# A change to a kernel

A Trainium2 kernel in raw Bass. Each change is traced through the code before it is run; then its result is given, and at the end why.

## The inputs

From the reference program:

~~~python
kernel_name = 'mk_vit_tower_d1_tok_img768_r4_e442e7'
~~~

The reference program's inputs, by name, type and shape:

~~~text
x: float32 [64, 3, 224, 224]
L0_tok_W: float32 [192, 768]
L0_tok_b: float32 [192]
L0_attn_qkv_w: float32 [576, 192]
L0_attn_qkv_b: float32 [576]
L0_attn_ln_g: float32 [192]
L0_attn_ln_b: float32 [192]
L0_ffn_W1: float32 [8, 768, 192]
L0_ffn_b1: float32 [8, 768]
L0_ffn_W2: float32 [8, 192, 768]
L0_ffn_b2: float32 [8, 192]
L0_ffn_Wr1: float32 [192, 192]
L0_ffn_br1: float32 [192]
L0_ffn_Wr2: float32 [8, 192]
L0_ffn_br2: float32 [8]
~~~

## The kernel

This version passes the check below. Parts that the changes do not touch are left out, as marked.

~~~python
from contextlib import ExitStack
import concourse.bass as bass
from concourse import mybir
F32 = mybir.dt.float32
F16 = mybir.dt.float16
BF16 = mybir.dt.bfloat16
U32 = mybir.dt.uint32
I32 = mybir.dt.int32
U16 = mybir.dt.uint16
ALU = mybir.AluOpType
ACT = mybir.ActivationFunctionType
AX = mybir.AxisListType
P = 128
IMAGES = 64
TOKENS = 196
DIM = 192
HI = DIM - P
# ... lines 18 to 20 left out
HEAD_DIM = 16
# ... lines 22 to 39 left out
W_SCALE = 2.0 ** 10
# ... lines 41 to 46 left out
EXPERTS = 8
HIDDEN = 768
FCH = HIDDEN // P
# ... lines 50 to 54 left out
TJ = T // P
# ... lines 56 to 59 left out
TAIL = 8
ROW = XROW + 16
PART = HIDDEN // 2
# ... lines 63 to 69 stand in the diff
MID = 4
MID_PS = 3
RING = 8
SELECT = EXPERTS
# ... lines 74 to 78 left out
HOT = 3
GATE_BLOCKS = 3
def wait(eng, sem, value):
    if not isinstance(value, int) or value > 0:
        eng.wait_ge(sem, value)
# ... lines 84 to 94 left out
        self.before = body + (k // STEPS) // 2
# ... lines 96 to 101 left out
        self.before = body + k // 2
class Router:
    def __init__(self, nc, ctx):
        def sb(name, shape, dt=F32):
            return ctx.enter_context(nc.sbuf_tensor(name, shape, dt))
# ... lines 107 to 114 left out
        self.before = sb("before", [P, P], BF16)
# ... lines 116 to 129 left out
def attention_phase(nc, x_t, w_tok, w_qk_a, w_qk_b, w_v_a, w_v_b, b_tok, b_qk, b_v, ln_cols, row_consts, ident_in,
# ... lines 131 to 133 left out
    with ctx:
        def sb(name, shape, dt=F32):
            return ctx.enter_context(nc.sbuf_tensor(name, shape, dt))
        def ps(name, shape, dt=F32):
            return ctx.enter_context(nc.psum_tensor(name, shape, dt))
        def sem(name):
            return ctx.enter_context(nc.semaphore(name))
# ... lines 141 to 198 left out
        blank = sb("blank", [P, ROW], U16)
# ... lines 200 to 205 left out
        rstd_n = sb("rstd_n", [HALF, TILES])
        shift_n = sb("shift_n", [HALF, TILES])
        xn_n = sb("xn_n", [HALF, TILES, DIM])
        row = [sb(f"row{i}", [HALF, TILES, XROW], F16) for i in range(2)]
        stage = [sb(f"stage{i}", [P, PART]) for i in range(3)]
        stage_2 = sb("stage_2", [P, W2_COLS])
        pack = sb("pack", [P, PACK - BIAS_COLS], BF16)
        wr1_stage = [sb(f"wr1_stage{i}", [P, DIM]) for i in range(3)]
        b1_rows = sb("b1_rows", [EXPERTS * FCH, P])
# ... lines 215 to 222 stand in the diff
        m_bank = ps("m_bank", [P, 512])
        p_bank = [ps(f"p_bank{i}", [P, 512]) for i in range(2)]
        back_tr = m_bank[0:HALF, 0:2 * P].rearrange("p (u h d) -> p u h d", u=2, h=HG)
        max_tr = m_bank[:, 2 * P:512].bitcast(F16).rearrange("p (u n) -> p u n", u=2)
        W1_PACK = pack[:, 0:W1_COLS].bitcast(F16).rearrange("p (b f) -> p b f", b=5)
# ... lines 228 to 230 left out
        consts_set = sem("consts_set")
# ... lines 232 to 291 left out
        w_hi_ready = sem("w_hi_ready")
# ... lines 293 to 296 left out
        bias_zeroed = sem("bias_zeroed")
        bias_stored = sem("bias_stored")
        SMALL = [(wr1_stage[0][:], wr1_a), (wr1_stage[1][0:HI], wr1_b), (wr1_stage[1][HI:P], wr1_a[0:HI]),
                 (wr1_stage[2][0:HI], wr1_a[HI:P]), (wr1_stage[2][HI:P], wr1_b), (router.br1[:], br1),
# ... lines 301 to 307 stand in the diff
            for hh in range(HG):
                at = which * HI + hh * HEAD_DIM
                LOADS.append((bqk[at:at + HEAD_DIM], b_qk[hh * ROWS:hh * ROWS + HEAD_DIM]))
# ... lines 311 to 321 left out
        SCALES = 4
        CONSTS = SCALES + 12 + 3 + 12
        block = ctx.enter_context(nc.Block())
        @block.sync
        def _(sp):
# ... lines 327 to 332 left out
            def store_parts(pr, low):
                if pr.there:
                    sp.wait_ge((plain_hi_ready, plain_lo_ready)[low], pr.u + 1)
                    sp.wait_ge((tilde_hi_ready, tilde_lo_ready)[low], pr.u + 1)
                    sp.dma_start(stack_parts[low], (qk_hi, qk_lo)[low][:].rearrange("p r b n -> p (r b n)")
                                 ).then_inc(parts_stored[low], 16)
            def stack(pr, low, g):
                if pr.there:
                    sp.wait_ge(parts_stored[low], 16 * (pr.u + 1))
# ... lines 342 to 346 left out
            def rows(dram, pr):
                return dram[bass.ds(pr.u, 1)].rearrange("o c p e -> p (o c) e")
            def store_h(pr):
                if pr.there:
                    sp.wait_ge(h_ready, 2 * pr.u + 2)
                    sp.dma_start(rows(total_rows, pr), h_buf[:]).then_inc(h_stored, 16)
            def load_h(pr):
                if pr.there:
                    sp.wait_ge(h_stored, 16 * (pr.u + 1))
                    sp.dma_start(h_in[:], rows(total_rows, pr)).then_inc(h_loaded, 16)
            def store_y(pr):
                if pr.there:
                    sp.wait_ge(y_ready, pr.u + 1)
                    sp.dma_start(rows(total_rows, pr), att[pr.q][:]).then_inc(y_stored[pr.q], 16)
            def store_rows(pr):
                if pr.there:
                    sp.wait_ge(row_lo_ready, pr.u + 1)
                    sp.dma_start(rows(split_rows, pr), row[pr.q][:]).then_inc(row_stored[pr.q], 16)
            def load_part(body, which):
# ... lines 366 to 369 left out
                for dst, src in (((stage[0][:], part(w1_a, 0, P)), (stage[1][0:HI], part(w1_b, 0, HI)),
                                  (stage[1][HI:P], part(w1_a, 0, HI))),
                                 ((stage[2][0:HI], part(w1_a, HI, P)), (stage[2][HI:P], part(w1_b, HI, P)),
                                  (stage_2[:], w2.rearrange("p e (t c) n -> p (e t) (c n)", t=2)[:, bass.ds(body, 1)]
                                   .rearrange("p o n -> p (o n)"))))[which]:
                    sp.dma_start(dst, src).then_inc(stage_in, 16)
            def store_part(body):
                sp.wait_ge(part_ready, 3 * body + 3)
                out = packed[bass.ds(body, 1)].rearrange("o p n -> (o p) n")
                sp.dma_start(out[:, 0:4 * PART], pack[:, 0:4 * PART]).then_inc(pack_stored, 16)
                sp.dma_start(out[0:HI, 4 * PART:W1_COLS], pack[0:HI, 4 * PART:W1_COLS]).then_inc(pack_stored, 16)
                sp.dma_start(out[:, W1_COLS:PACK - BIAS_COLS], pack[:, W1_COLS:]).then_inc(pack_stored, 16)
            def load_small(half):
                few = len(SMALL) // 2
                for dst, src in (SMALL[:few], SMALL[few:])[half]:
                    sp.dma_start(dst, src).then_inc(small_in, 16)
                if half:
                    sp.dma_start(b1_rows[:], b1).then_inc(bias_in, 16)
                    sp.dma_start(b2_rows[:], b2[0:EXPERTS]).then_inc(bias_in, 16)
            def blank_memory(n):
                if n == 0:
                    sp.wait_ge(setup_n, 1)
                if n < EXPERTS:
# ... lines 393 to 415 stand in the diff
                    sp.dma_start(wtok[:], w_tok).then_inc(wtok_in, 16)
                    load_x(Pair(0, 0, 0))
# ... lines 418 to 422 left out
                    for low in range(2):
                        store_parts(Pair(0, 0, 0), low)
                    for g in range(GROUPS):
                        for low in range(2):
                            stack(Pair(0, 0, 0), low, g)
# ... lines 428 to 474 left out
        def _(pe):
# ... lines 476 to 502 left out
            def transpose_xn(pr, n):
                if pr.there:
# ... lines 505 to 507 left out
                    for c in range(TILES):
                        last = nc.tensor.transpose(bank[:, c * HALF:(c + 1) * HALF], xn[:, c, n, :],
# ... lines 510 to 524 left out
            def project_v(pr, im, tiles):
# ... lines 526 to 532 left out
                if pr.there:
                    for c in tiles:
# ... lines 535 to 541 left out
                        last = nc.tensor.matmul(out, x_b[:, tokens], wv_bl[:], start=False, stop=True)
                    if c == 1:
                        last.then_inc(p_ready[im], 1)
            def transpose_back(st):
                if st.there:
# ... lines 547 to 549 left out
                    for u in range(2):
                        last = nc.tensor.transpose(m_bank[0:HALF, u * P:(u + 1) * P],
# ... lines 552 to 556 left out
            def scores(st, heads):
                if st.there:
# ... lines 559 to 561 left out
                    for hh in heads:
                        head = HG * st.group + hh
                        wait(pe, max_ready, HG * st.s + hh - 1)
                        for u in range(2):
                            last = nc.tensor.matmul(s_bank[hh % 2][0:HALF, u, 0:TOKENS],
# ... lines 567 to 570 left out
            def scores_less_max(st, heads):
                if st.there:
                    if heads[0] == 0:
                        pe.wait_ge(max_rows_ready, st.s + 1)
                    for hh in heads:
                        head = HG * st.group + hh
                        wait(pe, probs_ready, HG * st.s + hh - 1)
                        for v in range(2):
                            out = t_bank[hh % 2][0:HALF, v, 0:TOKENS]
                            last = nc.tensor.matmul(out, k_stack[st.q][:, head, head_cols(st, v)],
                                                    q_stack[st.q][:, head, head_cols(st)], start=True, stop=True)
                        last.then_inc(t_ready, 1)
            def mix(st):
                if st.there:
# ... lines 585 to 588 left out
                    for v in range(2):
                        for hh in range(HG):
                            last = nc.tensor.matmul(o_bank[32 * hh:32 * hh + 32, 0:TOKENS],
# ... lines 592 to 594 left out
            def transpose_max(st):
                if st.there:
                    pe.wait_ge(max_parts_ready, st.s + 1)
                    wait(pe, att_ready, st.s - 2)
                    for u in range(2):
                        last = nc.tensor.transpose(max_tr[:, u, 0:HALF], max_parts[st.odd][:, u, :],
# ... lines 601 to 664 left out
        def _(dve):
# ... lines 666 to 684 left out
            for i in range(2):
                nc.vector.memset(v_buf[i][:, :, :, HEAD_DIM:HEAD_DIM + 1], 1.0).then_inc(consts_set, 1)
            dve.wait_ge(weights_in, 16 * len(LOADS))
            nc.vector.tensor_scalar(bqk_scaled[0:HI], bqk[0:HI, 0:GROUPS], plain_scale[0:HI, 0:1], None, ALU.mult
                                    ).then_inc(consts_set, 1)
            nc.vector.tensor_copy(bqk_scaled[HI:P], bqk[HI:P, GROUPS:2 * GROUPS]).then_inc(consts_set, 1)
            nc.vector.tensor_copy(ident16[:], ident[:]).then_inc(consts_set, 1)
# ... lines 692 to 695 left out
            for whole, high in ((wqk_a, wqk_ah), (wqk_b, wqk_bh)):
                for which in range(2):
                    nc.vector.tensor_copy(blocks(high[:])[:, which], single(whole[:])[:, which]).then_inc(consts_set, 1)
            nc.vector.tensor_copy(wv_ah[:], wv_a[:]).then_inc(consts_set, 1)
            nc.vector.tensor_copy(wv_bh[:], wv_b[:]).then_inc(consts_set, 1)
            dve.wait_ge(consts_set, CONSTS - 6)
            for whole, high, low, n in ((wqk_a, wqk_ah, wqk_al, P), (wqk_b, wqk_bh, wqk_bl, HI)):
                for which in range(2):
                    nc.vector.tensor_tensor(blocks(low[0:n])[:, which], single(whole[0:n])[:, which],
                                            blocks(high[0:n])[:, which], ALU.subtract).then_inc(consts_set, 1)
            nc.vector.tensor_tensor(wv_al[:], wv_a[:], wv_ah[:], ALU.subtract).then_inc(consts_set, 1)
            nc.vector.tensor_tensor(wv_bl[0:HI], wv_b[0:HI], wv_bh[0:HI], ALU.subtract).then_inc(consts_set, 1)
            def set_up_rows():
                nc.vector.memset(blank[:], 0).then_inc(setup_n, 1)
# ... lines 710 to 712 left out
            def prepare_router():
                nc.vector.memset(router.wr1[:], 0.0).then_inc(wr1_split, 1)
                nc.vector.memset(router.wr2[1][HI:P], 0.0).then_inc(wr1_split, 1)
                dve.wait_ge(small_in, 16 * len(SMALL))
                dve.wait_ge(wr1_split, 2)
                for i in range(3):
                    nc.vector.tensor_scalar(router.wr1[:, i, 0:DIM], wr1_stage[i][:], W_SCALE, None, ALU.mult
# ... lines 720 to 723 left out
                nc.vector.scalar_tensor_tensor(router.wr1[:, 3, 0:DIM], wr1_stage[0][:], W_SCALE,
                                               router.wr1[:, 0, 0:DIM], ALU.mult, ALU.subtract).then_inc(wr1_split, 1)
                nc.vector.scalar_tensor_tensor(router.wr1[0:HI, 4, 0:DIM], wr1_stage[1][0:HI], W_SCALE,
                                               router.wr1[0:HI, 1, 0:DIM], ALU.mult, ALU.subtract
                                               ).then_inc(wr1_split, 1)
                nc.vector.tensor_copy(router.carry[:], router.first_slot[:]).then_inc(wr1_split, 1)
            def split_biases():
                def op(ins, n):
# ... lines 732 to 746 stand in the diff
                                               ALU.subtract).then_inc(part_ready, 1)
                nc.vector.scalar_tensor_tensor(W1_PACK[0:HI, 4], stage[1][0:HI], W_SCALE, W1_PACK[0:HI, 1], ALU.mult,
                                               ALU.subtract).then_inc(part_ready, 1)
# ... lines 750 to 788 left out
            def take_h(pr, half):
                if pr.there:
                    dve.wait_ge(p_ready[half], patch_uses(pr.u, half))
# ... lines 792 to 911 left out
        def _(act):
            def high_patches(pr, tile):
                if pr.there:
# ... lines 915 to 918 left out
                    cols = slice(tile * HALF, (tile + 1) * HALF)
# ... lines 920 to 951 left out
            def copy_max_rows(st):
                if st.there:
# ... lines 954 to 956 left out
                    cols = slice(st.image * TOKENS, (st.image + 1) * TOKENS)
# ... lines 958 to 966 left out
            def split_high(pr):
                if pr.there:
# ... lines 969 to 971 left out
                    nc.scalar.copy(x_b[:], xt_b[:]).then_inc(x_high, 1)
# ... lines 973 to 983 left out
            def take_high_plain(pr):
                if pr.there:
# ... lines 986 to 989 left out
                    nc.scalar.copy(qk_hi[:, 0], padded[:, :, 1:TOKENS + 1]).then_inc(plain_hi_ready, 1)
# ... lines 991 to 1006 left out
            def high_rows(pr):
                if pr.there:
                    act.wait_ge(xn_n_ready, TILES * (pr.u + 1))
                    wait(act, row_stored[pr.q], 16 * pr.before)
                    nc.scalar.copy(row[pr.q][:, :, 0:DIM], xn_n[:]).then_inc(row_hi_ready, 1)
            def high_part(body, which):
                if which == 0:
                    act.wait_ge(stage_in, 16 * 6 * body + 16 * 6)
                    wait(act, pack_stored, 16 * 3 * body)
                    for i in range(3):
                        nc.scalar.activation(W1_PACK[:, i], stage[i][:], ACT.Identity, scale=W_SCALE
                                             ).then_inc(w_hi_ready, 1)
                else:
                    nc.scalar.copy(pack[:, W1_COLS:W1_COLS + W2_COLS], stage_2[:]).then_inc(w_hi_ready, 1)
            def fill_pipeline():
                for u in range(2):
                    pr = Pair(0, 0, u)
                    take_xt_b(pr)
                    split_high(pr)
# ... lines 1026 to 1064 left out
        def _(pool):
# ... lines 1066 to 1076 left out
            def layernorm(pr):
                if pr.there:
                    pool.wait_ge(h_ready, 2 * (pr.u + 1))
                    nc.gpsimd.tensor_tensor(centred[:], h_buf[:], meanvar[:, :, 0:1].to_broadcast([HALF, TILES, DIM]),
                                            ALU.subtract).then_inc(centred_ready, 1)
# ... lines 1082 to 1088 left out
            def split_patches(pr, tiles):
                if pr.there:
                    for tile in tiles:
                        cols = slice(tile * HALF, (tile + 1) * HALF)
                        pool.wait_ge(x_hi_ready, TILES * pr.u + tile + 1)
                        nc.gpsimd.tensor_tensor(x_lo[:, :, cols], x_buf[pr.q][:, :, cols], x_hi[:, :, cols],
                                                ALU.subtract).then_inc(x_lo_ready[tile // 2], 1)
# ... lines 1096 to 1101 left out
            def sum_rows(pr):
                if pr.there:
                    pool.wait_ge(att_ready, (pr.u + 1) * STEPS)
                    pool.wait_ge(h_loaded, 16 * (pr.u + 1))
                    nc.gpsimd.tensor_tensor(att[pr.q][:], att[pr.q][:], h_in[:], ALU.add).then_inc(y_ready, 1)
            def inverse_deviation_n(pr):
                if pr.there:
                    pool.wait_ge(meanvar_n_ready, TILES * (pr.u + 1))
                    nc.gpsimd.tensor_tensor(var_n[:], meanvar_n[:, :, 1], eps_n[:], ALU.add).then_inc(var_n_ready, 1)
# ... lines 1111 to 1117 left out
            def low_rows(pr):
                if pr.there:
                    pool.wait_ge(row_hi_ready, pr.u + 1)
                    wait(pool, row_stored[pr.q], 16 * pr.before)
                    nc.gpsimd.tensor_tensor(row[pr.q][:, :, DIM:XROW], xn_n[:], row[pr.q][:, :, 0:DIM], ALU.subtract
                                            ).then_inc(row_lo_ready, 1)
            def low_part(body):
                pool.wait_ge(w_hi_ready, 4 * body + 4)
                nc.gpsimd.tensor_tensor(pack[:, W1_COLS + W2_COLS:], stage_2[:], pack[:, W1_COLS:W1_COLS + W2_COLS],
                                        ALU.subtract).then_inc(part_ready, 1)
            def step(body, kk):
                k = kk % STEPS
                if kk == -FILL:
                    first, second = Pair(0, 0, 0), Pair(0, 0, 1)
                    split_patches(first, (0, 1, 2, 3))
                    split_patches(second, (0, 1))
                    pool.wait_ge(consts_set, CONSTS)
# ... lines 1135 to 1168 left out
def expert_phase(nc, packed, slots, total_rows, split_rows, router):
    ctx = ExitStack()
    with ctx:
        def sb(name, shape, dt=F32):
            return ctx.enter_context(nc.sbuf_tensor(name, shape, dt))
        def ps(name, shape, dt=F32):
# ... lines 1175 to 1181 stand in the diff
        rh = [sb(f"rh{i}", [P, 2, GT]) for i in range(2)]
        score = sb("score", [P, GTILES, EXPERTS])
        top = sb("top", [P, GTILES, 8])
# ... lines 1185 to 1246 left out
        above = sb("above", [P, REST, TJ])
        below = sb("below", [P, REST, TJ])
        valid = sb("valid", [P, REST, TJ])
        keep = sb("keep", [P, REST, TJ], I32)
        unused = sb("unused", [P, REST, TJ])
        instead = sb("instead", [P, REST, TJ], I32)
        wst = [sb(f"wst{i}", [P, 2, PACK], BF16) for i in range(DEEP)]
        xT = [sb(f"xT{i}", [P, 3, T], F16) for i in range(DEEP)]
        xe = [sb(f"xe{i}", [HI + 3, T], F16) for i in range(DEEP)]
        tail = [sb(f"tail{i}", [P, TJ, TAIL], U16) for i in range(DEEP)]
        gate_m = sb("gate_m", [P, TJ])
        gate_sum = sb("gate_sum", [P, TJ])
        gate = [sb(f"gate{i}", [P, TJ]) for i in range(2)]
        kept = sb("kept", [P, TJ], I32)
        dest = [sb(f"dest{i}", [P, TJ], I32) for i in range(2)]
# ... lines 1262 to 1267 stand in the diff
        r_bank = ps("r_bank", [P, 2, GT])
        small_bank = ps("small_bank", [P, 512])
# ... lines 1270 to 1272 left out
        consts_set = sem("consts_set2")
# ... lines 1274 to 1290 left out
        w_in = [sem(f"w_in{i}") for i in range(DEEP)]
        xT_in = [sem(f"xT_in{i}") for i in range(DEEP)]
        tail_in = [sem(f"tail_in{i}") for i in range(DEEP)]
# ... lines 1294 to 1296 left out
        mh_ready = sem("mh_ready")
        ml_ready = sem("ml_ready")
# ... lines 1299 to 1309 stand in the diff
        PICK = 10
        TILES_KNOWN = 25
# ... lines 1312 to 1320 left out
        def tile_there(i):
            return 0 <= i < NT
        block = ctx.enter_context(nc.Block())
        @block.sync
        def _(sp):
# ... lines 1326 to 1331 left out
            def load_tile(i):
                q = i % DEEP
# ... lines 1334 to 1336 left out
                    sp.wait_ge(plan, TILES_KNOWN)
                e = sp.value_load(expert_i[0:1, i:i + 1], min_val=0, max_val=EXPERTS - 1)
# ... lines 1339 to 1344 stand in the diff
                    for g in range(SELECT - 1):
                        sp.wait_ge(sent[g], SENT)
                last = i + SELECT - 1
                if last < FGROUPS:
                    sp.wait_ge(sent[last % RING], SENT * (last // RING + 1))
                sp.dma_start_transpose(xT[q][:].bitcast(U16), slots[bass.ds(at, T), 0:XROW]).then_inc(xT_in[q], 16)
                wait(sp, gate_step, gate_steps(i - DEEP + 1))
                wait(sp, added, 16 * TJ * (i - DEEP + 1))
                sp.dma_start(tail[q][:], slots[bass.ds(at, T), XROW:XROW + TAIL].rearrange("(j p) c -> p j c", p=P)
# ... lines 1354 to 1356 left out
            for it in range(ITERATIONS):
                load_rows(it + AHEAD)
                if tile_there(it - SELECT):
                    load_tile(it - SELECT)
            sp.wait_ge(added, 16 * TJ * NT)
        @block.tensor
        def _(pe):
            def transpose_rows(g):
                if group_there(g):
                    pe.wait_ge(rows_in[g % RING], 16 * (g // RING + 1))
                    wait(pe, xt_ready, g)
                    for b in range(3):
                        for j in range(GTILES):
                            last = nc.tensor.transpose(x_bank[:, b, j * P:(j + 1) * P],
                                                       row[g % RING][:, j, b * P:(b + 1) * P], router.ident16[:])
                    last.then_inc(xt_ps_ready, 1)
            def router_hidden(g):
                if group_there(g):
                    pe.wait_ge(xt_ready, g + 1)
                    wait(pe, rh_ready, 2 * g)
                    for n in range(2):
                        for b, x in enumerate((0, 1, 2, 0, 1)):
                            last = nc.tensor.matmul(r_bank[:, n, :], router.wr1[:, b, n * P:(n + 1) * P],
                                                    xt[g % 2][:, x, :], start=(b == 0), stop=(b == 4))
                    last.then_inc(r1_ready, 1)
            def router_scores(g):
                if group_there(g):
# ... lines 1384 to 1386 left out
                    for j in range(GTILES):
                        cols = slice(j * P, (j + 1) * P)
                        nc.tensor.matmul(score_ps[:, j, :], rh[g % 2][:, 0, cols], router.wr2[0][:], start=True,
                                         stop=False)
                        last = nc.tensor.matmul(score_ps[:, j, :], rh[g % 2][:, 1, cols], router.wr2[1][:], start=False,
                                                stop=True)
                    last.then_inc(score_ps_ready, 1)
# ... lines 1394 to 1404 left out
            def list_others(e):
                if 0 <= e < EXPERTS:
                    pe.wait_ge(placed, PLACE * FGROUPS)
                    pe.wait_ge(hot_ready, e + 1)
                    for b in range(SPARE_TILES):
                        last = nc.tensor.matmul(spare_ps[:, e, :], hot[e % HOT][:, b, :], listed[:, b, e, :],
                                                start=(b == 0), stop=(b == SPARE_TILES - 1))
                    last.then_inc(spares_ready, 1)
            def hidden(n):
                i, c = n // FCH, n % FCH
                q = i % DEEP
                if c == 0:
                    pe.wait_ge(w_in[q], 16 * (i // DEEP + 1))
                    pe.wait_ge(xT_in[q], 16 * (i // DEEP + 1))
                wait(pe, ml_ready, n - MID_PS + 1)
                o = mid_bank[n % MID_PS][:]
                def w(b, k=P):
                    at = b * PART + (c % PCHUNKS) * P
                    return wst[q][0:k, c // PCHUNKS, at:at + P].bitcast(F16)
# ... lines 1424 to 1429 left out
                nc.tensor.matmul(o, w(4, HI + 3), xe[q][:], start=False, stop=True).then_inc(mid_ready, 1)
            def project(n):
# ... lines 1432 to 1455 stand in the diff
                router_hidden(it)
                count(it - 1)
# ... lines 1458 to 1460 left out
            pe.wait_ge(consts_set, CONSTS)
            for it in range(COMPUTE, ITERATIONS + 1):
                for c in range(FCH):
                    n = FCH * (it - COMPUTE) + c
                    if 0 <= n < FCH * NT:
# ... lines 1466 to 1474 left out
                    list_others(FCH * (it - FULL - SELECT) + c - LAG)
                    if 0 <= n - LAG < FCH * NT:
                        project(n - LAG)
        @block.vector
# ... lines 1479 to 1492 stand in the diff
                    dve.wait_ge(score_ps_ready, g + 1)
                    nc.vector.tensor_tensor(score[:], score_ps, router.br2[:], ALU.add).then_inc(routed, 1)
# ... lines 1495 to 1499 left out
                    nc.vector.tensor_tensor(gap[q][:], top[:, :, 1], top[:, :, 0], ALU.subtract).then_inc(routed, 1)
# ... lines 1501 to 1509 left out
                    nc.vector.tensor_tensor(onehot[q][:], ids[:].unsqueeze(1).unsqueeze(1).to_broadcast(shape),
                                            top_id[:].unsqueeze(3).to_broadcast(shape), ALU.is_equal).then_inc(routed, 1)
# ... lines 1512 to 1712 left out
            def take_low_mid(n):
                dve.wait_ge(mh_ready, n + 1)
                wait(dve, used, n - MID + 1)
                nc.vector.scalar_tensor_tensor(ml[n % MID][:], mid_bank[n % MID_PS][:], 0.0, mh[n % MID][:],
                                               ALU.max, ALU.subtract).then_inc(ml_ready, 1)
            def tile_gates(i):
                q = i % 2
                words = tail[i % DEEP][:].rearrange("p j c -> p (j c)").bitcast(F32).rearrange("p (j c) -> p j c", j=TJ)
                token = tail[i % DEEP][:].rearrange("p j c -> p (j c)").bitcast(I32).rearrange("p (j c) -> p j c", j=TJ)
                base = gate_steps(i)
                dve.wait_ge(tail_in[i % DEEP], 16 * (i // DEEP + 1))
# ... lines 1724 to 1727 left out
                if i >= FULL:
# ... lines 1729 to 1731 left out
                    wait(dve, added, 16 * TJ * (i - 1))
                    nc.vector.tensor_tensor(dest[q][:], kept[:], instead[:, i - FULL, :], ALU.bitwise_or
                                            ).then_inc(gate_step, 1)
                    nc.vector.tensor_tensor(gate_sum[:], gate_m[:], words[:, :, 3], ALU.add).then_inc(gate_step, 1)
                    dve.wait_ge(gate_step, base + 4)
                    nc.vector.tensor_tensor(gate[q][:], gate_sum[:], valid[:, i - FULL, :], ALU.mult
                                            ).then_inc(gate_step, 1)
                else:
                    dve.wait_ge(gate_step, base + 1)
# ... lines 1741 to 1752 stand in the diff
                    if tile_there(i):
                        take_low_mid(FCH * i + c)
                    if c == 0:
                        gates(it - 1)
                    elif c == 1:
                        if tile_there(i - 1):
                            evict(i - 1)
# ... lines 1760 to 1764 left out
                    elif c == 4:
                        if tile_there(i):
# ... lines 1767 to 1777 left out
        def _(act):
            def take_xt(g):
                if group_there(g):
                    act.wait_ge(xt_ps_ready, g + 1)
                    wait(act, r1_ready, g - 1)
                    nc.scalar.copy(xt[g % 2][:], x_bank).then_inc(xt_ready, 1)
            def router_relu(g):
                if group_there(g):
                    act.wait_ge(r1_ready, g + 1)
                    wait(act, score_ps_ready, g - 1)
                    for n in range(2):
                        nc.scalar.activation(rh[g % 2][:, n, :], r_bank[:, n, :], ACT.Relu, bias=router.br1[:, n:n + 1],
                                             scale=1.0 / W_SCALE).then_inc(rh_ready, 1)
# ... lines 1791 to 1796 left out
            def copy_edge(i):
                if tile_there(i):
                    q = i % DEEP
                    act.wait_ge(xT_in[q], 16 * (i // DEEP + 1))
                    wait(act, used, FCH * (i - DEEP + 1))
                    nc.scalar.copy(xe[q][0:HI, :], xT[q][0:HI, 1, :]).then_inc(xe_ready, 1)
            def take_high_mid(n):
# ... lines 1804 to 1817 stand in the diff
                router_relu(it)
                if it + 1 < COMPUTE:
                    take_xt(it + 1)
            act.wait_ge(consts_set, CONSTS)
            copy_edge(0)
            for it in range(COMPUTE, ITERATIONS + 1):
                i = it - COMPUTE
                for c in range(FCH):
                    if tile_there(i):
                        take_high_mid(FCH * i + c)
# ... lines 1828 to 1840 stand in the diff
                           allow_small_or_imprecise_dtypes=True).then_inc(masks_set, 1)
            nc.gpsimd.iota(row_no[:], [[P, TJ]], base=0, channel_multiplier=1,
# ... lines 1843 to 1854 left out
            def send(g):
                if group_there(g):
# ... lines 1857 to 1859 left out
                    for j in range(GTILES):
                        for k in range(2):
                            nc.gpsimd.indirect_dma_start(
                                out=slots,
                                out_offset=bass.IndirectOffsetOnAxis(ap=spot[g % RING][:, j, k:k + 1], axis=0),
                                in_=row[g % RING][:, j, :].bitcast(U16), in_offset=None).then_inc(sent[g % RING], 16)
            def add_rows(i):
                if tile_there(i):
                    q = i % 2
                    token = tail[i % DEEP][:].rearrange("p j c -> p (j c)").bitcast(U32).rearrange(
                        "p (j c) -> p j c", j=TJ)
                    pool.wait_ge(evicted, TJ * (i + 1))
                    pool.wait_ge(gate_step, gate_steps(i + 1))
                    wait(pool, added, 16 * TJ * i)
                    for j in range(TJ):
                        to = token[:, j, 0:1] if i < FULL else dest[q][:, j:j + 1].bitcast(U32)
                        nc.gpsimd.indirect_dma_start(
                            out=total_rows, out_offset=bass.IndirectOffsetOnAxis(ap=to, axis=0),
                            in_=y_out[q][:, j, :], in_offset=None, compute_op=ALU.add).then_inc(added, 16)
            for it in range(ITERATIONS + 1):
                number_tokens(it)
                add_rows(it - COMPUTE - 1)
                send(it - 1)
def build(nc, x_t, w_tok, w_qk_a, w_qk_b, w_v_a, w_v_b, b_tok, b_qk, b_v, ln_cols, row_consts, ident, w1_a, w1_b, w2, b1,
          wr1_a, wr1_b, br1, wr2_a, wr2_b, br2, b2, expert_ids, out):
    packed = nc.dram_tensor("packed", (2 * EXPERTS, P, PACK), BF16).ap()
    slots = nc.dram_tensor("slots", (EXPERTS * CAP, ROW), U16).ap()
    stack_parts = nc.dram_tensor("stack_parts", (2, P, 2 * BLOCKS * COLS), F16).ap()
    split = nc.dram_tensor("split_rows", (ROWS_ALL, XROW), F16).ap()
    def by_pair(rows):
        return rows.rearrange("(u c p) e -> u c p e", c=TILES, p=HALF)
    with ExitStack() as ctx:
        router = Router(nc, ctx)
        attention_phase(nc, x_t, w_tok, w_qk_a, w_qk_b, w_v_a, w_v_b, b_tok, b_qk, b_v, ln_cols, row_consts, ident,
                        w1_a, w1_b, w2, b1, wr1_a, wr1_b, br1, wr2_a, wr2_b, br2, b2, expert_ids, packed, slots,
                        stack_parts, by_pair(out), by_pair(split), router)
        expert_phase(nc, packed, slots, out, split.rearrange("(g t) e -> g t e", t=GT), router)
def layout(x, L0_tok_W, L0_tok_b, L0_attn_qkv_w, L0_attn_qkv_b, L0_attn_ln_g, L0_attn_ln_b, L0_ffn_W1, L0_ffn_b1,
# ... lines 1898 to 1908 left out
    row_consts = np.zeros((P, 2 + HG), np.float32)
# ... lines 1910 to 1951 left out
~~~

## The check

Each version is built for the chip and then run in the instruction-level simulator with its race detector on. The run must end, and the outputs must be finite and agree with the reference within bounds. A version can fail by a data race, a semaphore race, a deadlock, NaN or inf, wrong values, a read of memory that it has not written, or a refusal by the build. The simulator fills memory that was never written with NaN and refuses most reads of bytes that still belong to an earlier tile. The race detector takes semaphore waits and drains, with what follows from them, as order. Queue order serves between TensorE's matmuls and transposes, except in the row-tile case below; on another engine it does not order a compute instruction's write after an earlier compute instruction's read, whatever the distance. It also counts as data races, when nothing orders them, two engines on one PSUM bank and 32-partition quadrant, reads included; two matmuls from different row tiles of one tiling mode into one bank and quadrant; and two Pool instructions in which different Q7 cores both read or both write the same 16 partitions, the cores being counted from each operand's start partition. A wait on an engine's compute instruction covers its earlier compute instructions. Most reads of SBUF or PSUM bytes last written under another tensor's name are refused, padding included.

## Change 1, to the kernel above

~~~diff
--- before.py
+++ after.py
@@ -63,7 +63,7 @@
 PCHUNKS = FCH // 2
 W1_COLS = 5 * PART
 W2_COLS = PCHUNKS * DIM
-BIAS_COLS = DIM // 2
+BIAS_COLS = DIM
 PACK = W1_COLS + 2 * W2_COLS + BIAS_COLS
 LAG = 2
 DEEP = 3
@@ -215,8 +215,7 @@
         b1_rest = [sb(f"b1_rest{i}", [EXPERTS * FCH, P]) for i in range(3)]
         b1_split = sb("b1_split", [EXPERTS * FCH, 3, P], F16)
         b2_rows = sb("b2_rows", [EXPERTS, DIM])
-        b2_rest = [sb(f"b2_rest{i}", [EXPERTS, DIM]) for i in range(3)]
-        b2_split = sb("b2_split", [EXPERTS, 3, DIM], BF16)
+        b2_scaled = sb("b2_scaled", [EXPERTS, DIM])
         s_bank = [ps(f"s_bank{i}", [P, 2, 256]) for i in range(2)]
         t_bank = [ps(f"t_bank{i}", [P, 2, 256]) for i in range(2)]
         o_bank = ps("o_bank", [P, 512])
@@ -301,7 +300,7 @@
                  (router.wr2[0][:], wr2_a), (router.wr2[1][0:HI], wr2_b), (router.br2[:], br2),
                  (router.ids[:], expert_ids)]
         WR1_OPS = 9
-        BIAS_OPS = 12
+        BIAS_OPS = 7
         LOADS = [(wqk_a[:], w_qk_a), (wqk_b[:], w_qk_b), (wv_a[:], w_v_a), (wv_b[:], w_v_b), (btok[:], b_tok),
                  (bv[:], b_v), (lnc[:], ln_cols), (rowc[:], row_consts), (ident[:], ident_in)]
         for which in range(2):
@@ -393,23 +392,21 @@
                     sp.dma_start(slots[n * CAP:n * CAP + T].rearrange("(p j) c -> p j c", p=P),
                                  blank[:].unsqueeze(1).to_broadcast([P, TJ, ROW])).then_inc(blanked, 16)
                 elif n == EXPERTS:
-                    zeros = blank[:, 0:BIAS_COLS].bitcast(BF16).unsqueeze(1).to_broadcast([P, 2 * EXPERTS, BIAS_COLS])
-                    sp.dma_start(packed[:, :, PACK - BIAS_COLS:].rearrange("h p n -> p h n"), zeros
-                                 ).then_inc(bias_zeroed, 16)
-                elif n == EXPERTS + 1:
                     zeros = blank[HI:P, 0:PART].bitcast(BF16).unsqueeze(1).to_broadcast([P - HI, 2 * EXPERTS, PART])
                     sp.dma_start(packed[:, HI:P, 4 * PART:W1_COLS].rearrange("h p n -> p h n"), zeros
                                  ).then_inc(bias_zeroed, 16)
             def store_biases():
                 sp.wait_ge(bias_split, BIAS_OPS)
-                sp.wait_ge(bias_zeroed, 32)
+                sp.wait_ge(bias_zeroed, 16)
                 for h in range(2 * EXPERTS):
                     sp.dma_start(packed[h, HI:HI + 3, 4 * PART:W1_COLS].bitcast(F16)
                                  .rearrange("r (c f) -> c r f", c=PCHUNKS),
                                  b1_split[PCHUNKS * h:PCHUNKS * (h + 1)]).then_inc(bias_stored, 16)
                 for t in range(2):
-                    sp.dma_start(packed.rearrange("(e t) p n -> e t p n", t=2)[:, t, 0:3, PACK - BIAS_COLS:],
-                                 b2_split[:, :, t * BIAS_COLS:(t + 1) * BIAS_COLS]).then_inc(bias_stored, 16)
+                    half = DIM // 2
+                    sp.dma_start(packed.rearrange("(e t) p n -> e t p n", t=2)[:, t, :, PACK - BIAS_COLS:].bitcast(F32),
+                                 b2_scaled[:, t * half:(t + 1) * half].unsqueeze(1).to_broadcast([EXPERTS, P, half])
+                                 ).then_inc(bias_stored, 16)
             def step(body, kk):
                 k = kk % STEPS
                 if kk == -FILL:
@@ -732,15 +729,13 @@
                     ins.then_inc(bias_split, 1)
                     dve.wait_ge(bias_split, n)
                 dve.wait_ge(bias_in, 32)
-                n = 0
-                for rows, rest, split in ((b1_rows, b1_rest, b1_split), (b2_rows, b2_rest, b2_split)):
-                    op(nc.vector.tensor_scalar(rest[0][:], rows[:], W_SCALE, None, ALU.mult), n + 1)
-                    op(nc.vector.tensor_copy(split[:, 0], rest[0][:]), n + 2)
-                    op(nc.vector.tensor_tensor(rest[1][:], rest[0][:], split[:, 0], ALU.subtract), n + 3)
-                    op(nc.vector.tensor_copy(split[:, 1], rest[1][:]), n + 4)
-                    op(nc.vector.tensor_tensor(rest[2][:], rest[1][:], split[:, 1], ALU.subtract), n + 5)
-                    op(nc.vector.tensor_copy(split[:, 2], rest[2][:]), n + 6)
-                    n += 6
+                op(nc.vector.tensor_scalar(b1_rest[0][:], b1_rows[:], W_SCALE, None, ALU.mult), 1)
+                op(nc.vector.tensor_copy(b1_split[:, 0], b1_rest[0][:]), 2)
+                op(nc.vector.tensor_tensor(b1_rest[1][:], b1_rest[0][:], b1_split[:, 0], ALU.subtract), 3)
+                op(nc.vector.tensor_copy(b1_split[:, 1], b1_rest[1][:]), 4)
+                op(nc.vector.tensor_tensor(b1_rest[2][:], b1_rest[1][:], b1_split[:, 1], ALU.subtract), 5)
+                op(nc.vector.tensor_copy(b1_split[:, 2], b1_rest[2][:]), 6)
+                op(nc.vector.tensor_scalar(b2_scaled[:], b2_rows[:], W_SCALE, None, ALU.mult), 7)
             def low_part(body):
                 dve.wait_ge(w_hi_ready, 4 * body + 3)
                 nc.vector.scalar_tensor_tensor(W1_PACK[:, 3], stage[0][:], W_SCALE, W1_PACK[:, 0], ALU.mult,
@@ -1175,7 +1170,6 @@
             return ctx.enter_context(nc.psum_tensor(name, shape, dt))
         def sem(name):
             return ctx.enter_context(nc.semaphore(name))
-        three = sb("three", [P, P], BF16)
         ids, first_slot, carry = router.ids, router.first_slot, router.carry
         row = [sb(f"row_r{i}", [P, GTILES, ROW], F16) for i in range(RING)]
         xt = [sb(f"xt2{i}", [P, 3, GT], F16) for i in range(2)]
@@ -1262,6 +1256,7 @@
         mh = [sb(f"mh{i}", [P, T], BF16) for i in range(MID)]
         ml = [sb(f"ml{i}", [P, T], BF16) for i in range(MID)]
         y_out = [sb(f"y_out{i}", [P, TJ, DIM]) for i in range(2)]
+        gated_b2 = sb("gated_b2", [P, TJ, DIM])
         mid_bank = [ps(f"mid_bank{i}", [P, 512]) for i in range(MID_PS)]
         y_bank = [ps(f"y_bank{i}", [P, 2, 256]) for i in range(2)]
         x_bank = ps("x_bank", [P, 512]).bitcast(F16)[:, 0:3 * GT].rearrange("p (b n) -> p b n", b=3)
@@ -1299,11 +1294,13 @@
         used = sem("used")
         evicted = sem("evicted")
         added = sem("added")
+        bias_gated = sem("bias_gated")
+        y_half = sem("y_half")
         number_ready = sem("number_ready")
         listed_ready = sem("listed_ready")
         hot_ready = sem("hot_ready")
         spares_ready = sem("spares_ready")
-        CONSTS = 5
+        CONSTS = DEEP
         ROUTE = 10
         GATES = 4
         PLACE = 5
@@ -1339,6 +1336,7 @@
                 at = sp.value_load(base_i[0:1, i:i + 1], min_val=0, max_val=EXPERTS * CAP - T)
                 wait(sp, used, FCH * (i - DEEP + 1))
                 wait(sp, xe_ready, i - DEEP + 1)
+                wait(sp, bias_gated, i - DEEP + 1)
                 sp.dma_start(wst[q][:], packed.rearrange("(e t) p n -> e t p n", t=2)[bass.ds(e, 1)]
                              .rearrange("o t p n -> p (o t) n")).then_inc(w_in[q], 16)
                 if i == 0:
@@ -1432,24 +1430,21 @@
                 i, c = n // FCH, n % FCH
                 q = i % DEEP
                 pe.wait_ge(ml_ready, n + 1)
-                if c == 0:
-                    wait(pe, evicted, TJ * i)
                 at = W1_COLS + (c % PCHUNKS) * DIM
                 high = wst[q][:, c // PCHUNKS, at:at + DIM]
                 low = wst[q][:, c // PCHUNKS, W2_COLS + at:W2_COLS + at + DIM]
                 for j in range(TJ):
                     cols = slice(j * P, (j + 1) * P)
                     o = y_bank[j // 2][:, j % 2, 0:DIM]
+                    if c == 0 and j % 2 == 0:
+                        wait(pe, evicted, TJ * (i - 1) + j + 2)
                     nc.tensor.matmul(o, mh[n % MID][:, cols], high, start=(c == 0 and j % 2 == 0), stop=False,
                                      skip_group_check=True)
                     nc.tensor.matmul(o, mh[n % MID][:, cols], low, start=False, stop=False, skip_group_check=True)
-                    last = nc.tensor.matmul(o, ml[n % MID][:, cols], high, start=False, stop=False,
+                    last = nc.tensor.matmul(o, ml[n % MID][:, cols], high, start=False, stop=(c == FCH - 1),
                                             skip_group_check=True)
-                if c == FCH - 1:
-                    for j in range(TJ):
-                        last = nc.tensor.matmul(y_bank[j // 2][:, j % 2, 0:DIM], three[:],
-                                                wst[q][:, :, PACK - BIAS_COLS:], start=False, stop=True,
-                                                skip_group_check=True)
+                    if c == FCH - 1 and j == 1:
+                        last.then_inc(y_half, 1)
                 last.then_inc(used, 1)
             transpose_rows(0)
             for it in range(COMPUTE):
@@ -1479,14 +1474,11 @@
         def _(dve):
             for s in range(RING):
                 nc.vector.memset(row[s][:, :, XROW:ROW], 0.0).then_inc(rows_set, 1)
-            nc.vector.memset(three[:], 0.0).then_inc(consts_set, 1)
             for i in range(DEEP):
                 nc.vector.memset(xe[i][HI:HI + 3, :], 1.0).then_inc(consts_set, 1)
             for s in range(4):
                 nc.vector.memset(scan[s][:, 0:4], 0.0)
             nc.vector.tensor_copy(taken[:], first_slot[:])
-            dve.wait_ge(consts_set, 4)
-            nc.vector.memset(three[0:3, :], 1.0).then_inc(consts_set, 1)
             def route(g):
                 if group_there(g):
                     q = g % 2
@@ -1741,12 +1733,17 @@
                     nc.vector.tensor_tensor(gate[q][:], gate_m[:], words[:, :, 3], ALU.add).then_inc(gate_step, 1)
             def evict(i):
                 q = i % 2
-                dve.wait_ge(used, FCH * (i + 1))
+                dve.wait_ge(bias_gated, i + 1)
                 dve.wait_ge(gate_step, gate_steps(i + 1))
                 wait(dve, added, 16 * TJ * (i - 1))
-                for j in (2, 3):
-                    nc.vector.tensor_scalar(y_out[q][:, j, :], y_bank[j // 2][:, j % 2, 0:DIM], gate[q][:, j:j + 1],
-                                            None, ALU.mult).then_inc(evicted, 1)
+                for j in range(TJ):
+                    if j == 0:
+                        dve.wait_ge(y_half, i + 1)
+                    elif j == 2:
+                        dve.wait_ge(used, FCH * (i + 1))
+                    nc.vector.scalar_tensor_tensor(y_out[q][:, j, :], y_bank[j // 2][:, j % 2, 0:DIM],
+                                                   gate[q][:, j:j + 1], gated_b2[:, j, :], ALU.mult, ALU.add
+                                                   ).then_inc(evicted, 1)
             for it in range(ITERATIONS + 1):
                 i = it - COMPUTE
                 for c in range(FCH):
@@ -1804,14 +1801,15 @@
                 act.wait_ge(mid_ready, n + 1)
                 wait(act, used, n - MID + 1)
                 nc.scalar.activation(mh[n % MID][:], mid_bank[n % MID_PS][:], ACT.Relu).then_inc(mh_ready, 1)
-            def evict(i):
+            def gate_bias(i):
                 q = i % 2
-                act.wait_ge(used, FCH * (i + 1))
                 act.wait_ge(gate_step, gate_steps(i + 1))
-                wait(act, added, 16 * TJ * (i - 1))
-                for j in (0, 1):
-                    nc.scalar.mul(y_out[q][:, j, :], y_bank[j // 2][:, j % 2, 0:DIM], gate[q][:, j:j + 1]
-                                  ).then_inc(evicted, 1)
+                wait(act, evicted, TJ * i)
+                b2_row = wst[i % DEEP][:, :, PACK - BIAS_COLS:].bitcast(F32)
+                for j in range(TJ):
+                    last = nc.scalar.mul(gated_b2[:, j, :].rearrange("p (t n) -> p t n", t=2), b2_row,
+                                         gate[q][:, j:j + 1])
+                last.then_inc(bias_gated, 1)
             take_xt(0)
             for it in range(COMPUTE):
                 gap_exponentials(it - 1)
@@ -1828,13 +1826,12 @@
                     if c == 0:
                         gap_exponentials(it - 1)
                         take_xt(it)
-                    elif c == 1:
-                        if tile_there(i - 1):
-                            evict(i - 1)
                     elif c == 2:
                         router_relu(it)
                     elif c == 5:
                         copy_edge(i + 1)
+                        if tile_there(i):
+                            gate_bias(i)
         @block.gpsimd
         def _(pool):
             nc.gpsimd.iota(tile_no[:], [[1, REST]], base=0, channel_multiplier=0,
~~~

### Trace

1. The diff, in order.
   - `BIAS_COLS` goes from 96 to 192, so `PACK` grows by 96 bf16 columns. This touches `packed` and `wst`.
   - `b2_rest` and `b2_split` give way to `b2_scaled` [8, 192] fp32.
   - `BIAS_OPS` goes from 12 to 7.
   - `blank_memory` loses the DMA that zeroed the bias columns, and `bias_zeroed` is waited at 16.
   - `store_biases` writes b2 in fp32, replicated over 128 rows.
   - `split_biases` keeps six b1 ops and one b2 op.
   - Expert phase: `three` goes; `gated_b2`, `bias_gated` and `y_half` arrive; `CONSTS` becomes `DEEP` = 3.
   - `load_tile` also waits on `bias_gated`.
   - `project` waits per bank, drops the bias matmuls and raises `y_half`.
   - The Vector preamble loses the memsets of `three` and one wait.
   - `evict` runs wholly on Vector; Scalar runs `gate_bias` at c == 5.

2. Layout. With FCH = 6 and PCHUNKS = 3, PART = 384, W1_COLS = 1920 and W2_COLS = 576. PACK = 1920 + 1152 + 192 = 3264. `PACK - BIAS_COLS` stays 3072, so `pack` and `store_part` are unmoved. The view `[:, t, :, 3072:].bitcast(F32)` is [8, 128, 96]. Its row step of 3264 and its start of 3072 are even, so every fp32 element is aligned. The source is [8, 128, 96] with a step of 0 on the middle dim; the Trainium skill's DMA page lets a source repeat, and partitions come from dim 0. There are 8 × 128 runs on 8 engines, far below 65,535. The shapes close.

3. Is every byte of the bias columns written before the load of `wst`? The two DMAs (t = 0, 1) cover all 8 experts, 128 rows and 192 bf16 columns, so the removed zeroing has nothing left to cover. Rows 64 to 127 of `4 * PART:W1_COLS` are still zeroed by the one DMA at n == EXPERTS, which gives 16, the waited value. Rows 64 to 66 are then overwritten after that wait. `bias_stored` still receives 16 + 2 DMAs of 16 each, so a final count need not change. Whether a left-out line waits on `bias_zeroed` again is not shown.

4. `split_biases`: op n increments and then waits n, for n = 1..7. Op 7 reads `b2_rows` after `bias_in` 32 and writes `b2_scaled`; `store_biases` waits 7. Closed.

5. Scale. Before, three bf16 parts of W_SCALE * b2 were summed into PSUM and multiplied by the gate. Now y = PSUM * gate + (W_SCALE * b2) * gate. It is the same expression, with the bias now in fp32. Half t holds columns 96t..96t+95, and `gated_b2` views (t n) the same way. Values agree.

6. Preamble. `CONSTS` = 3 equals the three memsets of `xe`; PE and Scalar wait 3 before using `xe`. The removed last memset also came after the `scan` memsets and the copy into `taken`, so 5 used to cover them. Does anything lose cover? `consts_set` at 3 no longer covers those writes. On Vector, `route` increments `routed` after them, and a wait on that covers earlier Vector instructions; its waits lie in left-out lines, between dependent steps such as `score` to `top`. `scan` and `taken` serve later placing, and no printed reader depended on the 5. Nothing printed breaks.

7. `project`, tile 0: c == 0 waits evicted at -2 and 0, both skipped. Tile 1: j = 0 waits 4*0 + 2 = 2, j = 2 waits 4. Tile i: 4(i-1)+2, then 4i. Bank `y_bank[0]` holds j = 0, 1, and Vector evicts in order 0, 1, 2, 3, so 4(i-1)+2 means bank 0 of tile i-1 is read out; 4i means bank 1 too. All increments now come from one engine, so no different increment can meet the intermediate value.

8. `y_half` sits on the last matmul of j == 1 at c == 5; `used` sits on that of j == 3, a different instruction. Matmuls complete in program order, so `y_half` = i+1 covers j = 0 and 1. Vector then reads bank 0 while PE writes bank 1: separate banks, no collision. For j = 2 Vector waits `used` 6(i+1). PE on tile i+1 may fill bank 0 while Vector reads bank 1, again separate.

9. Accumulation bits: start at c == 0 with j even clears the whole bank, and j odd then overwrites on clear bits. This start comes only after the bank's eviction. The new stop flag has no hardware effect per the Trainium skill's PSUM page. Closed.

10. `gate_bias(i)` reads `wst[i % DEEP]` with no wait on `w_in`. Is the read ordered? At c == 5 Scalar has already run `take_high_mid(6i+5)`, which waits `mid_ready` 6i+6. That increment comes from a PE matmul behind `pe.wait_ge(w_in[q], ...)`. The order follows. The reverse: `load_tile(i)` waits `bias_gated` i-2, so tile i-3, the slot's last user, has been read; the increment on the fourth mul covers the first three.

11. `gated_b2` has one buffer. `gate_bias(i)` waits evicted 4i, so evict(i-1) has read it; evict(i) waits `bias_gated` i+1. First tile: the wait is 0 and is skipped. Write and read alternate. `gate[q]`: Scalar's read for i is ordered before `tile_gates(i+2)` by evict(i)'s wait on `bias_gated`. Vector's own read in evict(i) is ordered by evict(i+1)'s wait on `used` 6(i+2), since PE in tile i+1 waited evicted 4(i+1). `y_out[q]` still waits `added` 64(i-1), and `add_rows` waits evicted 4(i+1).

12. Can these waits form a cycle? In iteration i Vector runs `take_low_mid` for c = 0..5, evict(i-1) at c == 1 and, as its place suggests, the gates at c == 4 (that call is left out). Evict(i-1) needs `gate_bias(i-1)` from Scalar's c == 5 of the previous iteration, and PE's project(6i-1), issued at c == 1 after hidden(6i+1). hidden(6i+1) needs `ml_ready` 6i-1, already given. project(6i) at c == 2 needs evict(i-1); ml for it came at c == 0. `gate_bias(i)` needs evict(i-1) and the gates of i, both before Vector's iteration i+1. Even gates at c == 5 would do, as `take_high_mid(6i+5)` precedes. Ahead of it `copy_edge(i+1)` needs load_tile(i+1), which needs `bias_gated` i-1, `used` 6(i-1) and `added` for tiles to i-2: all earlier. Last trip i = NT: evict(NT-1) runs, and `gate_bias` is skipped by `tile_there`. No cycle.

13. Operands. `scalar_tensor_tensor` has one PSUM tensor input, one SBUF input and an SBUF pointer scalar, all starting at partition 0. Scalar's mul takes fp32 [128, 2, 96] with a step of 1632 words and a [P, 1] scale. `wst` is read under its own name. The widening `bitcast(F32)` on a three-dim view is new in the printed lines; `tail` was flattened first there, so whether the builder takes a strided one is unseen, though the last dim is contiguous and even.

14. Space: the expert phase grows by 1152 (`wst`) + 3072 (`gated_b2`) - 256 = 3968 bytes per partition. The total cannot be formed because many tensors are left out.

15. Weighing: no printed line leads to a fault. The riskiest new access is Scalar's read of `wst` without `w_in`; it is closed by `act.wait_ge(mid_ready, n + 1)` on one side and `wait(sp, bias_gated, i - DEEP + 1)` on the other. What remains is builder refusal of the bitcast or of space, and unseen waits. The forecast is a pass.

Verdict before the run: it passes the check (chance of passing: 82 in 100).

### Result

The version produced NaN or inf.

~~~text
NonfiniteError: packed has 256 nan elements, 0.030637254901960783%
~~~

## Trying a fix

The message reports 256 NaN elements in `packed`; 256 at 0.0306% makes the view 835584 = 2 * 128 * 3264 elements, one expert's load of `wst`. `store_biases` now puts fp32 words in the last `BIAS_COLS` columns, but that load still moves them as BF16. The low half of an fp32 word can have the bf16 NaN pattern although the word is finite. Rows are copies, so two such words among the 192 give 2 * 128 = 256. The `.bitcast(F32)` store of `b2_scaled` set this off; the F16 weights cannot, because finite F16 bits are never a bf16 NaN. A repair can load the bias as F32, so that its finiteness is still examined. Splitting the load does that and keeps the fp32 bias; `w_in` must then be waited at 32 per tile.

~~~diff
--- before.py
+++ after.py
@@ -1338,5 +1338,11 @@
                 wait(sp, xe_ready, i - DEEP + 1)
                 wait(sp, bias_gated, i - DEEP + 1)
-                sp.dma_start(wst[q][:], packed.rearrange("(e t) p n -> e t p n", t=2)[bass.ds(e, 1)]
+                body_cols = packed[:, :, 0:PACK - BIAS_COLS]
+                bias_cols = packed[:, :, PACK - BIAS_COLS:].bitcast(F32)
+                sp.dma_start(wst[q][:, :, 0:PACK - BIAS_COLS],
+                             body_cols.rearrange("(e t) p n -> e t p n", t=2)[bass.ds(e, 1)]
+                             .rearrange("o t p n -> p (o t) n")).then_inc(w_in[q], 16)
+                sp.dma_start(wst[q][:, :, PACK - BIAS_COLS:].bitcast(F32),
+                             bias_cols.rearrange("(e t) p n -> e t p n", t=2)[bass.ds(e, 1)]
                              .rearrange("o t p n -> p (o t) n")).then_inc(w_in[q], 16)
                 if i == 0:
@@ -1413,5 +1419,5 @@
                 q = i % DEEP
                 if c == 0:
-                    pe.wait_ge(w_in[q], 16 * (i // DEEP + 1))
+                    pe.wait_ge(w_in[q], 32 * (i // DEEP + 1))
                     pe.wait_ge(xT_in[q], 16 * (i // DEEP + 1))
                 wait(pe, ml_ready, n - MID_PS + 1)
~~~

The two loads cover the same bytes, and each reads them as a dtype under which they are finite. Both follow the waits on `used` and `bias_gated`, and the PE wait at 32 covers both before `mid_ready` lets Scalar read the bias. The bitcast comes before the register-held slice, so its step counts fp32 elements. Risks are a left-out wait on `w_in`, and a later fault that the early stop hid; neither shows in print. Chance of passing: 83 in 100.

The patched version passed the check.

The run confirms that loading the bias columns as F32, with `w_in` counted to 32, passes the check; nothing was run on a chip. It tests both hunks together. The same bits reach the same bytes as before, so this quiets the check rather than alters the data, though the bias is still examined as fp32. It gives up the single load per tile: a second DMA moves runs of 384 bytes.

## Why change 1 failed

The rule comes from the message: data that a DMA moves under a float dtype must be finite in that dtype. Before the change the values protected these lines, since `b2_split` held true bf16 parts.

On a chip, a copy with equal dtypes is a memcpy by the Trainium skill's DMA page, and Scalar reads the words as F32, so only the checker objects. That is not run.

The trace in hindsight. Steps 2 and 5 stopped short. Step 2 closed on "every fp32 element is aligned" and "The shapes close"; step 5 said the bias is "now in fp32" and "Values agree". Neither asked what the load of `wst` sees under the dtype printed in `nc.dram_tensor("packed", (2 * EXPERTS, P, PACK), BF16)`.

The printed code was enough to raise the question, though b2's values are not printed and the checker's rule is known only from the message. If b2 is drawn in full fp32, 8 × 192 = 1536 scaled values have arbitrary low halves, of which about one in 256 has an all-ones bf16 exponent, so some six non-finite elements before replication are to be expected.

Step 13 came near with "The widening `bitcast(F32)` on a three-dim view is new", but doubted the builder's view, not the values. The patched version keeps the stored values and that view, and loads those columns under the dtype in which they were written. Step 15's "no printed line leads to a fault" was false, and its list of remaining risks missed this one.

To carry over. When a change stores bits of one dtype in a buffer declared under another float dtype, check every DMA that moves them under the declared dtype: bits that are finite as written can read as NaN to the simulator. The low halves of fp32 words can do so under bf16, whereas finite fp16 bits cannot.
